# Pre-layernorm attention followed by a top-two mixture-of-experts feed-forward layer

A Trainium2 kernel in raw Bass, and a series of changes to it. Each change is traced through the code, then its result is given.

The kernel runs `B` batches. Each passes through layer norm, 16-head attention over 18 slots, a second layer norm and a loop of `U` expert units. The tensor engine does matmuls and transposes, the scalar engine exponentials, Gelu and PSUM copies, the vector engine norms, row maxima and routing, and the gpsimd engine inverse square roots, low-order residues and expert sums. Each engine has one queue written in program order, and counting semaphores such as `exp_done`, `ln_rstd` and `down_done` order the engines against each other. Work of batch `b + 1` (norm, projection, row maxima) is placed inside the slots and units of batch `b`, and the last `DEFER` down projections of each batch but the last move into the next one. Buffers are reused: `hh` and `hl` are rings of `RING` slots, and `cwb` is a view of the bytes of `wf[:, 0, :]`.

## The inputs

The reference program's inputs, by name, type and shape:

~~~text
L0_attn_x: float32 [4, 512, 128]
L0_attn_Wq: float32 [128, 128]
L0_attn_bq: float32 [128]
L0_attn_Wk: float32 [128, 128]
L0_attn_bk: float32 [128]
L0_ffn_w_gate: float32 [8, 128]
L0_ffn_W1: float32 [8, 128, 512]
L0_ffn_b1: float32 [8, 512]
L0_ffn_W2: float32 [8, 512, 128]
L0_ffn_b2: float32 [8, 128]
~~~

## The kernel

This version passes the check below.

~~~python
from contextlib import ExitStack
import numpy as np
import concourse.bass as bass
from concourse import mybir
ALU = mybir.AluOpType
ACT = mybir.ActivationFunctionType
AX = mybir.AxisListType
F32 = mybir.dt.float32
F16 = mybir.dt.float16
U32 = mybir.dt.uint32
P = 128
WSCALE = 64.0
EPS = 1e-5
def preln_attention_moe(nc, x, wq, bq, wk, bk, w_gate, W1, b1, W2, b2, out):
    B, N, C = x.shape
    H, Dh = 16, C // 16
    E, _, F = W1.shape
    T = N // P
    G = H // 4
    HC = F // P
    RING = 8
    U = E * HC
    SCALE = float(C) ** -0.5
    assert C == P and Dh == 8 and N == 512
    with ExitStack() as ctx:
        def sb(name, shape, dt):
            return ctx.enter_context(nc.sbuf_tensor(name, shape, dt))
        def psum(name, shape, dt):
            return ctx.enter_context(nc.psum_tensor(name, shape, dt))
        def sem(name):
            return ctx.enter_context(nc.semaphore(name))
        ident = sb("ident", [P, P], F32)
        ident16 = sb("ident16", [P, P], F16)
        iota8 = sb("iota8", [P, E], F32)
        iota8i = sb("iota8i", [P, E], mybir.dt.int32)
        neg_half = sb("neg_half", [P, T], F32)
        pick = sb("pick", [2 * E, E, P], F16)
        wqk = sb("wqk", [P, 2 * C], F32)
        bqk = sb("bqk", [P, 2 * C], F32)
        rows = sb("rows", [P, P], F32)
        cols = sb("cols", [P, U + 2 * E], F32)
        b2s = sb("b2s", [P, E], F32)
        wf = sb("wf", [P, 2, U * P], F32)
        wh = sb("wh", [P, 2, U * P], F16)
        wl = sb("wl", [P, 2, U * P], F16)
        xt = sb("xt", [P, 2, T, C], F32)
        stats = sb("stats", [P, 2, T, 6], F32)
        mv = sb("mv", [P, 2, T, 2], F32)
        ve = sb("ve", [P, 2, T], F32)
        rstd = sb("rstd", [P, 2, T], F32)
        xn = sb("xn", [P, 2, T, C], F32)
        xT = sb("xT", [P, N], F32)
        qkf = sb("qkf", [P, T, 2 * C], F32)
        q_aug = sb("q_aug", [P, T, H, 32], F16)
        k_aug = sb("k_aug", [P, T, H, 32], F16)
        v_aug = sb("v_aug", [P, T, H, 32], F32)
        qT0 = sb("qT0", [P, G, N], F16)
        qT1 = sb("qT1", [P, 2, N], F16)
        kT = sb("kT", [P, G, N], F16)
        kTm = sb("kTm", [P, G, 4, N], F16)
        probs = sb("probs", [P, 4, 2, N], F32)
        avs = sb("avs", [P, 2, N], F32)
        rden = sb("rden", [P, 2, T, 4], F32)
        att = sb("att", [P, T, C], F32)
        x1 = sb("x1", [P, T, C], F32)
        x2f = sb("x2f", [P, N], F32)
        x2h = sb("x2h", [P, N], F16)
        x2l = sb("x2l", [P, N], F16)
        nl1 = sb("nl1", [P, T], F32)
        lsh = sb("lsh", [P, T, E], F32)
        gexp = sb("gexp", [P, T, E], F32)
        gsum = sb("gsum", [P, T], F32)
        grec = sb("grec", [P, T], F32)
        gate = sb("gate", [P, T, E], F32)
        top = sb("top", [P, T, 8], F32)
        topi = sb("topi", [P, T, 8], U32)
        topf = sb("topf", [P, T, 2], F32)
        pickd = sb("pickd", [P, 2, T, E], F32)
        cw = sb("cw", [P, T, E], F32)
        cwhl = sb("cwhl", [P, T, 2, E], F16)
        cwT = sb("cwT", [2 * E, N], F16)
        hf = sb("hf", [P, 4, N], F32)
        hh = sb("hh", [P, RING, N], F16)
        hl = sb("hl", [P, RING, N], F16)
        x1_prev = sb("x1_prev", [P, T, C], F32)
        ytmp = sb("ytmp", [P, 2, N], F32)
        accT = sb("accT", [P, N], F32)
        res = sb("res", [P, T, C], F32)
        cwb = wf[:, 0, :].rearrange("p (e n) -> p e n", e=E)
        SM = [psum(f"SM{i}", [P, N], F32) for i in range(2)]
        ST = psum("ST", [P, 2, 2, N], F32)
        AV = psum("AV", [P, N], F32)
        MISC = psum("MISC", [P, N], F32)
        MISC16 = MISC[:, :].bitcast(F16)
        SM16 = [s[:, :].bitcast(F16) for s in SM]
        UP = [ST[:, 0, i, :] for i in range(2)]
        Y = [ST[:, 1, i, :] for i in range(2)]
        s_const = sem("s_const")
        s_w = sem("s_w")
        s_rows = sem("s_rows")
        s_wf = [sem("s_w1"), sem("s_w2")]
        s_rowsT = sem("s_rowsT")
        s_cols = sem("s_cols")
        s_b2s = sem("s_b2s")
        s_wfs = sem("s_wfs")
        s_wh = sem("s_wh")
        s_wl = sem("s_wl")
        x_in = sem("x_in")
        ln_ve = [sem("ln1_ve"), sem("ln2_ve")]
        ln_rstd = [sem("ln1_rstd"), sem("ln2_rstd")]
        ln_done = [sem("ln1_done"), sem("ln2_done")]
        xT_full = sem("xT_full")
        xT_done = sem("xT_done")
        qk_full = sem("qk_full")
        qk_done = sem("qk_done")
        aug_hi = sem("aug_hi")
        aug_lo = sem("aug_lo")
        s_aug0 = sem("s_aug0")
        s_kTm = sem("s_kTm")
        kT_full = sem("kT_full")
        kT_done = sem("kT_done")
        qT_full = sem("qT_full")
        qT_done = sem("qT_done")
        km_in = [sem("km01_in"), sem("km23_in")]
        sm_full = sem("sm_full")
        sm_max = sem("sm_max")
        qr_full = sem("qr_full")
        qr_done = sem("qr_done")
        st_full = sem("st_full")
        exp_done = sem("exp_done")
        av_step = sem("av_step")
        av_done = sem("av_done")
        ot_full = sem("ot_full")
        ot_used = sem("ot_used")
        x1_done = sem("x1_done")
        x2_full = sem("x2_full")
        x2_done = sem("x2_done")
        x2l_done = sem("x2l_done")
        lg_full = sem("lg_full")
        lg_shift = sem("lg_shift")
        gexp_done = sem("gexp_done")
        cw_done = sem("cw_done")
        cwT_full = sem("cwT_full")
        cwT_done = sem("cwT_done")
        cwb_full = sem("cwb_full")
        cwb_done = sem("cwb_done")
        up_full = sem("up_full")
        gelu_done = sem("gelu_done")
        hh_done = sem("hh_done")
        hl_done = sem("hl_done")
        down_done = sem("down_done")
        comb_done = sem("comb_done")
        acc_done = sem("acc_done")
        fT_full = sem("fT_full")
        res_done = sem("res_done")
        x1p_done = sem("x1p_done")
        out_dma = sem("out_dma")
        dve_chain = sem("dve_chain")
        pool_chain = sem("pool_chain")
        SLOTS = 4 * G + 2
        SM_N = 4 * H
        PAIRS = G * 4 * 2
        LAG_DN = 4
        DEFER = 2 * HC
        QR = [-1, 3, 7, 11]
        def lead(b):
            return 16 if b == 0 else 32
        def sm_of_slot(b, s):
            if b == 0:
                starts = list(range(lead(0), SM_N, 4))
            else:
                starts = list(range(32, SM_N, 3)) + [SM_N]
            starts += [SM_N] * (SLOTS + 1)
            return list(range(starts[s], min(starts[s + 1], SM_N)))
        SM_FROM = 3
        def sm_of_unit(u):
            starts = [0]
            while len(starts) <= U:
                u_ = len(starts) - 1
                starts.append(min(starts[-1] + (0 if u_ < SM_FROM else 2 if u_ % 2 and 11 <= u_ < 25 else 1), 32))
            return list(range(starts[u], starts[u + 1])) if u < U else []
        def steps(b):
            return max(U, units_down(b) + LAG_DN)
        def units_down(b):
            return U if b == B - 1 else U - DEFER
        def ot_slot(g):
            return 4 * g + 6 if g < G - 1 else SLOTS - 1
        block = ctx.enter_context(nc.Block())
        @block.sync
        def _(sp):
            sp.dma_start(xt[:, 0, :, :], x[0].rearrange("(t p) c -> p t c", p=P)).then_inc(x_in, 16)
            sp.dma_start(wqk[:, 0:C], wq).then_inc(s_w, 16)
            sp.dma_start(wqk[:, C:2 * C], wk).then_inc(s_w, 16)
            sp.dma_start(bqk[:, 0:C], bq.partition_broadcast(P)).then_inc(s_w, 16)
            sp.dma_start(bqk[:, C:2 * C], bk.partition_broadcast(P)).then_inc(s_w, 16)
            sp.dma_start(wf[:, 0, :].rearrange("p (e h) -> p e h", e=E), W1.rearrange("e d h -> d e h")).then_inc(s_wf[0], 16)
            sp.dma_start(rows[0:U, :], b1.rearrange("e (c h) -> (e c) h", h=P)).then_inc(s_rows, 16)
            sp.dma_start(rows[U:U + E, :], w_gate).then_inc(s_rows, 16)
            sp.dma_start(rows[U + E:U + 2 * E, :], b2).then_inc(s_rows, 16)
            sp.dma_start(wf[:, 1, :].rearrange("p (e c d) -> p e c d", e=E, c=HC),
                         W2.rearrange("e (c p) d -> p e c d", p=P)).then_inc(s_wf[1], 16)
            for b in range(B):
                if b == 0:
                    sp.wait_ge(s_kTm, 1)
                for n in range(2):
                    sp.wait_ge(kT_done, 2 * b + n + 1)
                    gs = slice(2 * n, 2 * n + 2)
                    for j in range(4):
                        sp.dma_start(kTm[32 * j:32 * j + 32, gs, j, :], kT[32 * j:32 * j + 32, gs, :]).then_inc(km_in[n], 16)
                if b >= 2:
                    sp.wait_ge(res_done, b - 1)
                    sp.dma_start(out[b - 2].rearrange("(t p) c -> p t c", p=P), res[:, :, :]).then_inc(out_dma, 16)
                if b + 1 < B:
                    if b >= 1:
                        sp.wait_ge(x1_done, G * b)
                    sp.dma_start(xt[:, (b + 1) % 2, :, :], x[b + 1].rearrange("(t p) c -> p t c", p=P)).then_inc(x_in, 16)
            sp.wait_ge(res_done, B - 1)
            sp.dma_start(out[B - 2].rearrange("(t p) c -> p t c", p=P), res[:, :, :]).then_inc(out_dma, 16)
            sp.wait_ge(res_done, B)
            sp.dma_start(out[B - 1].rearrange("(t p) c -> p t c", p=P), res[:, :, :]).then_inc(out_dma, 16)
            sp.wait_ge(out_dma, 16 * B)
        @block.gpsimd
        def _(pool):
            chain = [0]
            def link(ins):
                chain[0] += 1
                ins.then_inc(pool_chain, 1)
                pool.wait_ge(pool_chain, chain[0])
            def inv_sqrt(b, ln):
                pool.wait_ge(ln_ve[ln], b + 1)
                pool.tensor_tensor(rstd[:, ln, :], ve[:, ln, :], neg_half[:, :], ALU.pow).then_inc(ln_rstd[ln], 1)
            link(pool.memset(ident[:, :], 0.0))
            pool.memset(neg_half[:, :], -0.5).then_inc(s_const, 1)
            pool.affine_select(out=ident[:, :], in_=ident[:, :], compare_op=ALU.not_equal, fill=1.0,
                               base=0, pattern=[[-1, P]], channel_multiplier=1).then_inc(s_const, 1)
            pool.wait_ge(s_const, 2)
            pool.tensor_copy(ident16[:, :], ident[:, :]).then_inc(s_const, 1)
            inv_sqrt(0, 0)
            pool.memset(kTm[:, :, :, :], 0.0).then_inc(s_kTm, 1)
            pool.iota(iota8i[:, :], pattern=[[1, E]], base=0, channel_multiplier=0).then_inc(s_const, 1)
            link(pool.memset(pick[:, :, :], 0.0))
            for half in range(2):
                link(pool.affine_select(out=pick[:, :, :], in_=pick[:, :, :], compare_op=ALU.not_equal, fill=1.0,
                                        base=-half * E, pattern=[[-1, E], [0, P]], channel_multiplier=1))
            for n in range(2):
                pool.wait_ge(s_wh, n + 1)
                pool.tensor_tensor(wl[:, n, :], wf[:, n, :], wh[:, n, :], ALU.subtract).then_inc(s_wl, 1)
            def add_expert(b, e):
                pool.wait_ge(comb_done, E * b + e + 1)
                if e >= 2:
                    pool.wait_ge(acc_done, (E - 1) * b + e - 1)
                pool.tensor_tensor(accT[:, :], accT[:, :], ytmp[:, e % 2, :], ALU.add).then_inc(acc_done, 1)
            for b in range(B):
                if b + 1 < B:
                    inv_sqrt(b + 1, 0)
                inv_sqrt(b, 1)
                if b >= 1:
                    add_expert(b - 1, E - 2)
                for u in range(U):
                    v = b * U + u
                    pool.wait_ge(gelu_done, v + 1)
                    pool.wait_ge(hh_done, v + 1)
                    if v >= RING:
                        pool.wait_ge(down_done, v - RING + 1)
                    pool.tensor_tensor(hl[:, u % RING, :], hf[:, u % 4, :], hh[:, u % RING, :],
                                       ALU.subtract).then_inc(hl_done, 1)
                    if b >= 1 and u == 1:
                        add_expert(b - 1, E - 1)
                    w = u - LAG_DN - 2
                    if b < B - 1 and w >= 0 and w % HC == HC - 1 and w >= HC:
                        add_expert(b, w // HC)
                for e in range((U - LAG_DN - 2) // HC, units_down(b) // HC if b < B - 1 else 0):
                    add_expert(b, e)
                if b + 1 < B:
                    pool.wait_ge(x1_done, G * (b + 1))
                    pool.tensor_copy(x1_prev[:, :, :], x1[:, :, :]).then_inc(x1p_done, 1)
        @block.scalar
        def _(act):
            qv = qkf[:, :, 0:C].rearrange("p t (h d) -> p t h d", d=Dh)
            kv = qkf[:, :, C:2 * C].rearrange("p t (h d) -> p t h d", d=Dh)
            def hi_part(b, n):
                act.wait_ge(qk_done, 2 * (b + 1))
                if b == 0:
                    act.wait_ge(s_aug0, 3)
                dst, src = [(k_aug[:, :, :, 0:8], kv), (k_aug[:, :, :, 8:16], kv), (q_aug[:, :, :, 0:8], qv),
                            (q_aug[:, :, :, 16:24], qv), (v_aug[:, :, :, 0:8], kv)][n]
                act.activation(dst, src, ACT.Copy).then_inc(aug_hi, 1)
            def take_kT(b, n):
                act.wait_ge(kT_full, 2 * b + n + 1)
                act.activation(kT[:, 2 * n:2 * n + 2, :].rearrange("p g n -> p (g n)"), SM16[n],
                               ACT.Copy).then_inc(kT_done, 1)
            def take_qr(b, g):
                act.wait_ge(qr_full, G * b + g + 1)
                act.activation(qT1[:, g % 2, :], MISC16[:, 0:N], ACT.Copy).then_inc(qr_done, 1)
            for n in range(4):
                hi_part(0, n)
            for n in range(2):
                take_kT(0, n)
            hi_part(0, 4)
            for n in range(2):
                act.wait_ge(s_wf[n], 16)
                act.activation(wf[:, n, :], wf[:, n, :], ACT.Copy, scale=WSCALE).then_inc(s_wfs, 1)
                act.wait_ge(s_wfs, n + 1)
                act.activation(wh[:, n, :], wf[:, n, :], ACT.Copy).then_inc(s_wh, 1)
            act.wait_ge(s_rowsT, 1)
            act.activation(cols[:, :], MISC[:, 0:U + 2 * E], ACT.Copy).then_inc(s_cols, 1)
            take_qr(0, 0)
            for b in range(B):
                for s in range(SLOTS):
                    for pr in range(2):
                        if s < 4 * G:
                            n = PAIRS * b + 2 * s + pr
                            act.wait_ge(st_full, n + 1)
                            if n >= 4:
                                act.wait_ge(av_step, (n - 4) // 2 + 1)
                            act.activation(probs[:, n % 4, :, :], ST[:, n % 2, :, :], ACT.Exp, scale=SCALE).then_inc(exp_done, 1)
                        if pr == 0 and s % 4 == 3 and s // 4 + 1 < G:
                            take_qr(b, s // 4 + 1)
                    if s == 4 * G and b + 1 < B:
                        for n in range(2):
                            hi_part(b + 1, n)
                    if s % 4 == 0 and s >= 4:
                        g = s // 4 - 1
                        act.wait_ge(av_step, 4 * (G * b + g + 1))
                        act.activation(avs[:, g % 2, :], AV[:, :], ACT.Copy).then_inc(av_done, 1)
                nxt = b + 1 < B
                if nxt:
                    for n in range(2, 5):
                        hi_part(b + 1, n)
                    for n in range(2):
                        take_kT(b + 1, n)
                act.wait_ge(x2_full, b + 1)
                act.activation(x2h[:, :], MISC[:, :], ACT.Copy).then_inc(x2_done, 1)
                act.activation(x2f[:, :], MISC[:, :], ACT.Copy).then_inc(x2_done, 1)
                act.wait_ge(lg_shift, b + 1)
                act.activation(gexp[:, :, :], lsh[:, :, :], ACT.Exp).then_inc(gexp_done, 1)
                for u in range(U):
                    v = b * U + u
                    act.wait_ge(up_full, v + 1)
                    if v >= 4:
                        act.wait_ge(hl_done, v - 3)
                    act.activation(hf[:, u % 4, :], UP[u % 2], ACT.Gelu, bias=cols[:, u:u + 1],
                                   scale=1.0 / WSCALE).then_inc(gelu_done, 1)
                    if nxt and u == U - 4:
                        take_qr(b + 1, 0)
                    e = u - 8
                    if 0 <= e < E:
                        act.wait_ge(cwb_full, E * b + e + 1)
                        if e == 0 and b >= 1:
                            act.wait_ge(comb_done, E * b)
                        act.activation(cwb[:, e, :], MISC[:, :], ACT.Copy, scale=1.0 / WSCALE).then_inc(cwb_done, 1)
        @block.vector
        def _(dve):
            chain = [0]
            def link(ins):
                chain[0] += 1
                ins.then_inc(dve_chain, 1)
                dve.wait_ge(dve_chain, chain[0])
            def ln_moments(ln, src):
                for t in range(T):
                    last = dve.bn_stats(stats[:, ln, t, :], src[:, t, :])
                link(last)
                for t in range(T):
                    last = dve.bn_aggr(mv[:, ln, t, :], stats[:, ln, t, :])
                link(last)
                dve.tensor_scalar(ve[:, ln, :], mv[:, ln, :, 1], EPS, None, ALU.add).then_inc(ln_ve[ln], 1)
            def ln_apply(b, ln, src):
                dve.wait_ge(ln_rstd[ln], b + 1)
                for t in range(T):
                    dve.tensor_scalar(xn[:, ln, t, :], src[:, t, :], mv[:, ln, t, 0:1], rstd[:, ln, t:t + 1],
                                      ALU.subtract, ALU.mult).then_inc(ln_done[ln], 1)
            def add_bias(b, n):
                dve.wait_ge(qk_full, 2 * b + n + 1)
                dve.tensor_tensor(qkf[:, 2 * n:2 * n + 2, :], SM[n][:, :].rearrange("p (t c) -> p t c", t=2),
                                  bqk[:, :].unsqueeze(1).broadcast_to([P, 2, 2 * C]), ALU.add).then_inc(qk_done, 1)
            def lo_part(b, n):
                dve.wait_ge(aug_hi, 5 * b + 2 * n + 1)
                dst, hi, c0 = [(k_aug[:, :, :, 16:24], k_aug[:, :, :, 0:8], C),
                               (q_aug[:, :, :, 8:16], q_aug[:, :, :, 0:8], 0)][n]
                dve.tensor_tensor(dst, qkf[:, :, c0:c0 + C].rearrange("p t (h d) -> p t h d", d=Dh), hi,
                                  ALU.subtract).then_inc(aug_lo, 1)
            def take_qT(b, n):
                dve.wait_ge(qT_full, 2 * b + n + 1)
                dve.tensor_copy(qT0[:, 2 * n:2 * n + 2, :].rearrange("p g n -> p (g n)"), SM16[n]).then_inc(qT_done, 1)
            def row_max(b, m):
                dve.wait_ge(sm_full, SM_N * b + m + 1)
                dve.tensor_reduce(q_aug[:, m % 4, m // 4, 24:25], SM[m % 2][:, :], AX.X, ALU.max,
                                  negate=True).then_inc(sm_max, 1)
            def first_row_max(m):
                dve.wait_ge(sm_full, m + 2)
                t = m % 4
                dve.tensor_reduce(q_aug[:, t:t + 2, m // 4, 24], ST[:, m // 2 % 2, :, :], AX.X, ALU.max,
                                  negate=True).then_inc(sm_max, 2)
            def take_xT(b):
                dve.wait_ge(xT_full, b + 1)
                dve.tensor_copy(xT[:, :], SM[0][:, :]).then_inc(xT_done, 1)
            def combine(b, e):
                dve.wait_ge(down_done, b * U + HC * (e + 1))
                dve.wait_ge(cwb_done, E * b + e + 1)
                if b + e == 0:
                    dve.wait_ge(s_b2s, 2)
                if e == 0 and b >= 1:
                    dve.wait_ge(fT_full, b)
                if e >= 3:
                    dve.wait_ge(acc_done, (E - 1) * b + e - 2)
                dst = accT[:, :] if e == 0 else ytmp[:, e % 2, :]
                dve.scalar_tensor_tensor(out=dst, in0=Y[e % 2], scalar=b2s[:, e:e + 1],
                                         in1=cwb[:, e, :], op0=ALU.add, op1=ALU.mult).then_inc(comb_done, 1)
                if b == B - 1 and e >= 1:
                    dve.wait_ge(comb_done, E * b + e + 1)
                    dve.tensor_tensor(accT[:, :], accT[:, :], ytmp[:, e % 2, :], ALU.add).then_inc(acc_done, 1)
            def finish(b):
                dve.wait_ge(fT_full, b + 1)
                if b >= 1:
                    dve.wait_ge(out_dma, 16 * b)
                if b + 1 < B:
                    dve.wait_ge(x1p_done, b + 1)
                src = x1_prev if b + 1 < B else x1
                dve.tensor_tensor(res[:, :, :], src[:, :, :], MISC[:, :].rearrange("p (t c) -> p t c", t=T),
                                  ALU.add).then_inc(res_done, 1)
            link(dve.memset(q_aug[:, :, :, :].rearrange("p t h r -> p (t h r)").bitcast(U32), 0))
            dve.memset(k_aug[:, :, :, :].rearrange("p t h r -> p (t h r)").bitcast(U32), 0).then_inc(s_aug0, 1)
            dve.wait_ge(x_in, 16)
            ln_moments(0, xt[:, 0, :, :])
            dve.memset(k_aug[:, :, :, 24:25], 1.0).then_inc(s_aug0, 1)
            ln_apply(0, 0, xt[:, 0, :, :])
            take_xT(0)
            link(dve.memset(v_aug[:, :, :, :], 0.0))
            dve.memset(v_aug[:, :, :, 8:9], 1.0).then_inc(s_aug0, 1)
            dve.wait_ge(s_w, 64)
            for n in range(2):
                add_bias(0, n)
            for n in range(2):
                lo_part(0, n)
            for n in range(2):
                take_qT(0, n)
            for m in range(0, lead(0), 2):
                first_row_max(m)
            dve.wait_ge(s_const, 4)
            dve.tensor_copy(iota8[:, :], iota8i[:, :]).then_inc(s_b2s, 1)
            dve.wait_ge(s_cols, 1)
            dve.tensor_scalar(b2s[:, :], cols[:, U + E:U + 2 * E], WSCALE, None, ALU.mult).then_inc(s_b2s, 1)
            for b in range(B):
                nxt = b + 1 < B
                for s in range(SLOTS):
                    for m in sm_of_slot(b, s):
                        row_max(b, m)
                    if nxt and s == 11:
                        dve.wait_ge(x_in, 16 * (b + 2))
                        ln_moments(0, xt[:, (b + 1) % 2, :, :])
                    if nxt and s == 12:
                        ln_apply(b + 1, 0, xt[:, (b + 1) % 2, :, :])
                    if nxt and s == 13:
                        take_xT(b + 1)
                    if nxt and s in (15, 16):
                        add_bias(b + 1, s - 15)
                    if nxt and s == 16:
                        lo_part(b + 1, 0)
                    for g in range(G):
                        if s == ot_slot(g):
                            dve.wait_ge(ot_full, G * b + g + 1)
                            ot = MISC[:, :].rearrange("p (t j r) -> p t j r", t=T, r=32)
                            link(dve.reciprocal(rden[:, g % 2, :, :], ot[:, :, :, 8]))
                            cols_g = slice(32 * g, 32 * g + 32)
                            dve.tensor_tensor(att[:, :, cols_g].rearrange("p t (j d) -> p t j d", d=Dh),
                                              ot[:, :, :, 0:8],
                                              rden[:, g % 2, :, :].unsqueeze(3).broadcast_to([P, T, 4, Dh]),
                                              ALU.mult).then_inc(ot_used, 1)
                            dve.wait_ge(ot_used, G * b + g + 1)
                            if b >= 1 and g == 0:
                                dve.wait_ge(x1p_done, b)
                            dve.tensor_tensor(x1[:, :, cols_g], xt[:, b % 2, :, cols_g], att[:, :, cols_g],
                                              ALU.add).then_inc(x1_done, 1)
                dve.wait_ge(x1_done, G * (b + 1))
                ln_moments(1, x1)
                ln_apply(b, 1, x1)
                if nxt:
                    lo_part(b + 1, 1)
                if b >= 1:
                    combine(b - 1, E - 2)
                dve.wait_ge(x2_done, 2 * (b + 1))
                dve.tensor_tensor(x2l[:, :], x2f[:, :], x2h[:, :], ALU.subtract).then_inc(x2l_done, 1)
                dve.wait_ge(lg_full, b + 1)
                lg = MISC[:, 0:T * E].rearrange("p (t e) -> p t e", e=E)
                def per_tile(a):
                    return a.unsqueeze(2).broadcast_to([P, T, E])
                link(dve.tensor_reduce(nl1[:, :], lg, AX.X, ALU.max))
                dve.tensor_tensor(lsh[:, :, :], lg, per_tile(nl1[:, :]), ALU.subtract).then_inc(lg_shift, 1)
                if nxt:
                    for n in range(2):
                        take_qT(b + 1, n)
                for u in range(steps(b) + 1):
                    if u < U:
                        v = b * U + u
                        dve.wait_ge(gelu_done, v + 1)
                        if v >= RING:
                            dve.wait_ge(down_done, v - RING + 1)
                        dve.tensor_copy(hh[:, u % RING, :], hf[:, u % 4, :]).then_inc(hh_done, 1)
                    if u == 0:
                        dve.wait_ge(gexp_done, b + 1)
                        link(dve.tensor_reduce(gsum[:, :], gexp[:, :, :], AX.X, ALU.add))
                        link(dve.reciprocal(grec[:, :], gsum[:, :]))
                        link(dve.tensor_tensor(gate[:, :, :], gexp[:, :, :], per_tile(grec[:, :]), ALU.mult))
                    if u == 1:
                        for t in range(T):
                            last = dve.max(top[:, t, :], gate[:, t, :])
                        link(last)
                        for t in range(T):
                            last = dve.max_index(topi[:, t, :], top[:, t, :], gate[:, t, :])
                        link(last)
                    if u == 2:
                        link(dve.tensor_copy(topf[:, :, :], topi[:, :, 0:2]))
                        for r in range(2):
                            last = dve.tensor_tensor(pickd[:, r, :, :], iota8[:, :].unsqueeze(1).broadcast_to([P, T, E]),
                                                     per_tile(topf[:, :, r]), ALU.is_equal)
                        link(last)
                    if u == 3:
                        link(dve.tensor_tensor(pickd[:, 0, :, :], pickd[:, 0, :, :], pickd[:, 1, :, :], ALU.add))
                        link(dve.tensor_tensor(cw[:, :, :], gate[:, :, :], pickd[:, 0, :, :], ALU.mult))
                        link(dve.tensor_copy(cwhl[:, :, 0, :], cw[:, :, :]))
                        dve.tensor_tensor(cwhl[:, :, 1, :], cw[:, :, :], cwhl[:, :, 0, :], ALU.subtract).then_inc(cw_done, 1)
                    if u == 7:
                        dve.wait_ge(cwT_full, b + 1)
                        dve.tensor_copy(cwT[:, :], MISC16[0:2 * E, 0:N]).then_inc(cwT_done, 1)
                    if b >= 1 and u == 1:
                        combine(b - 1, E - 1)
                    if b >= 1 and u == 5:
                        finish(b - 1)
                    if nxt:
                        for m in sm_of_unit(u):
                            row_max(b + 1, m)
                    w = u - LAG_DN - 1
                    if 0 <= w < units_down(b) and w % HC == HC - 1:
                        combine(b, w // HC)
            finish(B - 1)
        @block.tensor
        def _(pe):
            def turn_x(b):
                for t in range(T):
                    pe.wait_ge(ln_done[0], T * b + t + 1)
                    last = pe.transpose(SM[0][:, P * t:P * t + P], xn[:, 0, t, :], ident[:, :])
                last.then_inc(xT_full, 1)
            def project(b, t):
                pe.wait_ge(xT_done, b + 1)
                mm = pe.matmul(SM[t // 2][:, 256 * (t % 2):256 * (t % 2) + 256], xT[:, P * t:P * t + P],
                               wqk[:, :], start=True, stop=True)
                if t % 2:
                    mm.then_inc(qk_full, 1)
            def turn_k(b, n):
                pe.wait_ge(aug_hi, 5 * b + 2)
                pe.wait_ge(aug_lo, 2 * b + 1)
                for g in (2 * n, 2 * n + 1):
                    for t in range(T):
                        last = pe.transpose(SM16[n][:, N * (g % 2) + P * t:N * (g % 2) + P * t + P],
                                            k_aug[:, t, 4 * g:4 * g + 4, :].rearrange("p h r -> p (h r)"), ident16[:, :])
                last.then_inc(kT_full, 1)
            def turn_q(b, n):
                pe.wait_ge(aug_hi, 5 * b + 4)
                pe.wait_ge(aug_lo, 2 * b + 2)
                pe.wait_ge(kT_done, 2 * b + n + 1)
                for g in (2 * n, 2 * n + 1):
                    for t in range(T):
                        last = pe.transpose(SM16[n][:, N * (g % 2) + P * t:N * (g % 2) + P * t + P],
                                            q_aug[:, t, 4 * g:4 * g + 4, :].rearrange("p h r -> p (h r)"), ident16[:, :])
                last.then_inc(qT_full, 1)
            def score_max(b, m):
                if m % 32 == 0 or (b == 0 and m == lead(0)):
                    pe.wait_ge(km_in[m // 32], 64 * (b + 1))
                if m == 0 or (b == 0 and m == lead(0)):
                    pe.wait_ge(qT_done, 2 * (b + 1))
                if m >= 2:
                    pe.wait_ge(sm_max, SM_N * b + m - 1)
                h = m // 4
                pe.matmul(SM[m % 2][:, :], qT0[:, h // 4, P * (m % 4):P * (m % 4) + P], kTm[:, h // 4, h % 4, :],
                          start=True, stop=True).then_inc(sm_full, 1)
            def first_score_max(m):
                if m == 0:
                    pe.wait_ge(kT_done, 1)
                    pe.wait_ge(qT_done, 1)
                if m >= 4:
                    pe.wait_ge(sm_max, m - 2)
                rows_h = slice(32 * (m // 4), 32 * (m // 4) + 32)
                for t in (m % 4, m % 4 + 1):
                    pe.matmul(ST[:, m // 2 % 2, t % 2, :], qT0[rows_h, 0, P * t:P * t + P], kT[rows_h, 0, :],
                              start=True, stop=True).then_inc(sm_full, 1)
            def turn_qr(b, g):
                pe.wait_ge(sm_max, SM_N * b + 16 * (g + 1))
                if g >= 2:
                    pe.wait_ge(ot_used, G * b + g - 1)
                if g == 0 and b >= 1:
                    pe.wait_ge(cwb_done, E * b)
                for t in range(T):
                    last = pe.transpose(MISC16[:, P * t:P * t + P],
                                        q_aug[:, t, 4 * g:4 * g + 4, :].rearrange("p h r -> p (h r)"), ident16[:, :])
                last.then_inc(qr_full, 1)
            def score_pair(b, s, pr):
                g, c = s // 4, s % 4
                n = PAIRS * b + 2 * s + pr
                if n >= 2:
                    pe.wait_ge(exp_done, n - 1)
                if s == 0 and b >= 1:
                    pe.wait_ge(gelu_done, U * b) if pr == 0 else pe.wait_ge(comb_done, E * b - DEFER // HC)
                if c == 0:
                    pe.wait_ge(qr_done, G * b + g + 1)
                for k in (2 * pr, 2 * pr + 1):
                    mm = pe.matmul(ST[:, n % 2, k % 2, :], kTm[:, g, k, P * c:P * c + P], qT1[:, g % 2, :],
                                   start=True, stop=True)
                mm.then_inc(st_full, 1)
            def values(b, s):
                g, c = s // 4, s % 4
                if c == 0 and G * b + g >= 1:
                    pe.wait_ge(av_done, G * b + g)
                for j in range(4):
                    pe.wait_ge(exp_done, PAIRS * b + 2 * s + j // 2 + 1)
                    last = pe.matmul(AV[32 * j:32 * j + 32, :], v_aug[:, c, 4 * g + j, :],
                                     probs[:, (2 * s + j // 2) % 4, j % 2, :], start=(c == 0), stop=(c == T - 1))
                last.then_inc(av_step, 1)
            def turn_out(b, g):
                pe.wait_ge(av_done, G * b + g + 1)
                if g >= 1:
                    pe.wait_ge(ot_used, G * b + g)
                if g + 2 <= G:
                    pe.wait_ge(qr_done, G * b + g + 2)
                for t in range(T):
                    last = pe.transpose(MISC[:, P * t:P * t + P], avs[:, g % 2, P * t:P * t + P], ident[:, :])
                last.then_inc(ot_full, 1)
            def turn_sum(b):
                pe.wait_ge(acc_done, (E - 1) * (b + 1))
                if b + 1 < B:
                    pe.wait_ge(lg_shift, b + 2)
                for t in range(T):
                    last = pe.transpose(MISC[:, P * t:P * t + P], accT[:, P * t:P * t + P], ident[:, :])
                last.then_inc(fT_full, 1)
            pe.wait_ge(s_const, 3)
            turn_x(0)
            pe.wait_ge(s_w, 64)
            for t in range(T):
                project(0, t)
            for n in range(2):
                turn_k(0, n)
            for n in range(2):
                turn_q(0, n)
            pe.wait_ge(s_rows, 48)
            pe.transpose(MISC[:, 0:U + 2 * E], rows[0:U + 2 * E, :], ident[0:U + 2 * E, 0:U + 2 * E]).then_inc(s_rowsT, 1)
            for m in range(0, lead(0), 2):
                first_score_max(m)
            pe.wait_ge(s_cols, 1)
            turn_qr(0, 0)
            def down(b, w):
                e, c = w // HC, w % HC
                v = b * U + w
                pe.wait_ge(hh_done, v + 1)
                if c == 0 and e >= 2:
                    pe.wait_ge(comb_done, E * b + e - 1)
                ws = slice(P * w, P * w + P)
                pe.matmul(Y[e % 2], wh[:, 1, ws], hh[:, w % RING, :], start=(c == 0), stop=False)
                pe.matmul(Y[e % 2], wl[:, 1, ws], hh[:, w % RING, :], start=False, stop=False)
                pe.wait_ge(hl_done, v + 1)
                pe.matmul(Y[e % 2], wh[:, 1, ws], hl[:, w % RING, :], start=False, stop=(c == HC - 1)).then_inc(down_done, 1)
            for b in range(B):
                nxt = b + 1 < B
                for s in range(SLOTS):
                    sm = sm_of_slot(b, s)
                    for m in sm[0:1]:
                        score_max(b, m)
                    if nxt and s == SLOTS - 1:
                        turn_k(b + 1, 0)
                    for g in range(G):
                        if s == ot_slot(g):
                            turn_out(b, g)
                    if s < 4 * G:
                        score_pair(b, s, 0)
                    for m in sm[1:2]:
                        score_max(b, m)
                    if s < 4 * G:
                        score_pair(b, s, 1)
                    for m in sm[2:3]:
                        score_max(b, m)
                    for m in sm[3:4]:
                        score_max(b, m)
                    if s in QR:
                        turn_qr(b, QR.index(s))
                    if nxt and s == 15:
                        project(b + 1, 2)
                        project(b + 1, 3)
                    if 1 <= s <= 4 * G:
                        values(b, s - 1)
                    for m in sm[4:]:
                        score_max(b, m)
                    if nxt and s == 13:
                        turn_x(b + 1)
                    if nxt and s == 14:
                        project(b + 1, 0)
                        project(b + 1, 1)
                if b >= 1:
                    for w in range(U - DEFER, U - DEFER + 3):
                        down(b - 1, w)
                if nxt:
                    turn_k(b + 1, 1)
                if b >= 1:
                    for w in range(U - DEFER + 3, U - 3):
                        down(b - 1, w)
                for t in range(T):
                    pe.wait_ge(ln_done[1], T * b + t + 1)
                    last = pe.transpose(MISC[:, P * t:P * t + P], xn[:, 1, t, :], ident[:, :])
                last.then_inc(x2_full, 1)
                if nxt:
                    for n in range(2):
                        turn_q(b + 1, n)
                pe.wait_ge(x2_done, 2 * (b + 1))
                for t in range(T):
                    last = pe.matmul(MISC[:, E * t:E * t + E], x2f[:, P * t:P * t + P], cols[:, U:U + E],
                                     start=True, stop=True)
                last.then_inc(lg_full, 1)
                if b == 0:
                    pe.wait_ge(s_wl, 2)
                for u in range(steps(b)):
                    if u < U:
                        v = b * U + u
                        if u >= 2:
                            pe.wait_ge(gelu_done, v - 1)
                        w = slice(P * u, P * u + P)
                        pe.matmul(UP[u % 2], wh[:, 0, w], x2h[:, :], start=True, stop=False)
                        pe.matmul(UP[u % 2], wl[:, 0, w], x2h[:, :], start=False, stop=False)
                        if u == 0:
                            pe.wait_ge(x2l_done, b + 1)
                        pe.matmul(UP[u % 2], wh[:, 0, w], x2l[:, :], start=False, stop=True).then_inc(up_full, 1)
                    if u == 7:
                        pe.wait_ge(cw_done, b + 1)
                        if b >= 1:
                            pe.wait_ge(res_done, b)
                        for t in range(T):
                            last = pe.transpose(MISC16[0:2 * E, P * t:P * t + P],
                                                cwhl[:, t, :, :].rearrange("p a e -> p (a e)"), ident16[:, :])
                        last.then_inc(cwT_full, 1)
                    e = u - 8
                    if 0 <= e < E:
                        if e == 0:
                            pe.wait_ge(cwT_done, b + 1)
                        else:
                            pe.wait_ge(cwb_done, E * b + e)
                        pe.matmul(MISC[:, :], pick[:, e, :], cwT[:, :], start=True, stop=True).then_inc(cwb_full, 1)
                    if b >= 1 and u == 1:
                        for w in range(U - 3, U):
                            down(b - 1, w)
                    if b >= 1 and u == 5:
                        turn_sum(b - 1)
                    sm = sm_of_unit(u) if nxt else []
                    for m in sm[0:1]:
                        score_max(b + 1, m)
                    if nxt and u == U - 4:
                        turn_qr(b + 1, 0)
                    if 0 <= u - LAG_DN < units_down(b):
                        down(b, u - LAG_DN)
                    for m in sm[1:]:
                        score_max(b + 1, m)
            turn_sum(B - 1)
_INS = ["L0_attn_x", "L0_attn_Wq", "L0_attn_bq", "L0_attn_Wk", "L0_attn_bk",
        "L0_ffn_w_gate", "L0_ffn_W1", "L0_ffn_b1", "L0_ffn_W2", "L0_ffn_b2"]
def kernel(**inputs):
    import concourse.bacc as bacc
    from concourse.bass_utils import run_bass_kernel_spmd
    nc = bacc.Bacc("TRN2", target_bir_lowering=False, num_devices=1)
    arrays, args = {}, []
    for name in _INS:
        a = np.ascontiguousarray(inputs[name])
        arrays[name] = a
        args.append(nc.dram_tensor(name, a.shape, mybir.dt.from_np(a.dtype), kind="ExternalInput").ap())
    args.append(nc.dram_tensor("out", inputs["L0_attn_x"].shape, F32, kind="ExternalOutput").ap())
    preln_attention_moe(nc, *args)
    r = run_bass_kernel_spmd(nc, [arrays], core_ids=[0])
    return r.results[0]["out"]
~~~

## The check

Each version is built for the chip and then run in the instruction-level simulator with its race detector on. The run must end, and the outputs must be finite and agree with the reference within bounds. A version can fail by a data race (a PSUM bank conflict among them), a semaphore race, a deadlock, NaN or inf, wrong values, a read of memory that it has not written, or a refusal by the build. The simulator fills memory that was never written with NaN and refuses most reads of bytes that still belong to an earlier tile.

## Change 1, to the kernel above

~~~diff
--- before.py
+++ after.py
@@ -172,6 +172,11 @@
                 starts = list(range(32, SM_N, 3)) + [SM_N]
             starts += [SM_N] * (SLOTS + 1)
             return list(range(starts[s], min(starts[s + 1], SM_N)))
+        W_CHUNKS = 16
+        def w_chunk(i):
+            half = W_CHUNKS // 2
+            w = U * P // half
+            return i // half, slice(w * (i % half), w * (i % half) + w)
         SM_FROM = 3
         def sm_of_unit(u):
             starts = [0]
@@ -243,15 +248,21 @@
                 link(pool.affine_select(out=pick[:, :, :], in_=pick[:, :, :], compare_op=ALU.not_equal, fill=1.0,
                                         base=-half * E, pattern=[[-1, E], [0, P]], channel_multiplier=1))
             for n in range(2):
-                pool.wait_ge(s_wh, n + 1)
-                pool.tensor_tensor(wl[:, n, :], wf[:, n, :], wh[:, n, :], ALU.subtract).then_inc(s_wl, 1)
+                pool.wait_ge(s_wf[n], 16)
+                pool.tensor_scalar(wf[:, n, :], wf[:, n, :], WSCALE, None, ALU.mult).then_inc(s_wfs, 1)
+            for i in range(W_CHUNKS):
+                n, cs = w_chunk(i)
+                pool.wait_ge(s_wh, i + 1)
+                pool.tensor_tensor(wl[:, n, cs], wf[:, n, cs], wh[:, n, cs], ALU.subtract).then_inc(s_wl, 1)
+                if i == 10 and B > 1:
+                    inv_sqrt(1, 0)
             def add_expert(b, e):
                 pool.wait_ge(comb_done, E * b + e + 1)
                 if e >= 2:
                     pool.wait_ge(acc_done, (E - 1) * b + e - 1)
                 pool.tensor_tensor(accT[:, :], accT[:, :], ytmp[:, e % 2, :], ALU.add).then_inc(acc_done, 1)
             for b in range(B):
-                if b + 1 < B:
+                if 1 <= b < B - 1:
                     inv_sqrt(b + 1, 0)
                 inv_sqrt(b, 1)
                 if b >= 1:
@@ -297,11 +308,6 @@
             for n in range(2):
                 take_kT(0, n)
             hi_part(0, 4)
-            for n in range(2):
-                act.wait_ge(s_wf[n], 16)
-                act.activation(wf[:, n, :], wf[:, n, :], ACT.Copy, scale=WSCALE).then_inc(s_wfs, 1)
-                act.wait_ge(s_wfs, n + 1)
-                act.activation(wh[:, n, :], wf[:, n, :], ACT.Copy).then_inc(s_wh, 1)
             act.wait_ge(s_rowsT, 1)
             act.activation(cols[:, :], MISC[:, 0:U + 2 * E], ACT.Copy).then_inc(s_cols, 1)
             take_qr(0, 0)
@@ -316,6 +322,10 @@
                             act.activation(probs[:, n % 4, :, :], ST[:, n % 2, :, :], ACT.Exp, scale=SCALE).then_inc(exp_done, 1)
                         if pr == 0 and s % 4 == 3 and s // 4 + 1 < G:
                             take_qr(b, s // 4 + 1)
+                    if b == 0 and s < W_CHUNKS:
+                        n, cs = w_chunk(s)
+                        act.wait_ge(s_wfs, n + 1)
+                        act.activation(wh[:, n, cs], wf[:, n, cs], ACT.Copy).then_inc(s_wh, 1)
                     if s == 4 * G and b + 1 < B:
                         for n in range(2):
                             hi_part(b + 1, n)
~~~

The scaling of `wf` moves to the gpsimd engine, the `wh` and `wl` passes are split into `W_CHUNKS` pieces, with the `wh` pieces interleaved into the first batch's attention slots, and `inv_sqrt(1, 0)` moves among the `wl` pieces. Two things are to be checked: whether `inv_sqrt(1, 0)` is reached without a circular wait, and whether the tensor engine's `s_wl` wait covers every piece of `wl` it reads.

On gpsimd, `inv_sqrt(1, 0)` follows piece 10 and waits for `ln_ve[0]` at 2, which the vector engine raises in slot 11 of batch 0. Piece 10 needs `s_wh` at 11, raised by scalar slots 0 to 10; both increments of `s_wfs` stand ahead of every `wl` piece in the gpsimd queue. Through slot 11 no engine waits on a later gpsimd instruction: `ln_apply(b + 1, 0, ...)` stands in vector slot 12 and `turn_x(b + 1)` in tensor slot 13. The wait is met, and scalar slots 11 to 15 then feed the last five pieces.

`s_wl` now counts 16 pieces, so `pe.wait_ge(s_wl, 2)` alone covers two. Behind all 16, however, gpsimd runs `inv_sqrt(0, 1)`, which raises `ln_rstd[1]`. `ln_apply(0, 1, x1)` waits for it, and the tensor engine waits on `ln_done[1]` before the expert matmuls. The Trainium skill's GPSIMD Engine Reference says a core starts its next instruction after finishing its share of the current one, and completion joins all eight cores. Every `wl` piece, and the `wh` piece it waited for, is therefore written before those matmuls.

Verdict: it passes the check.

Result: the version passed the check.

## Change 2, on top of change 1

~~~diff
--- before.py
+++ after.py
@@ -723,7 +723,7 @@
                                      start=True, stop=True)
                 last.then_inc(lg_full, 1)
                 if b == 0:
-                    pe.wait_ge(s_wl, 2)
+                    pe.wait_ge(s_wl, W_CHUNKS)
                 for u in range(steps(b)):
                     if u < U:
                         v = b * U + u
~~~

The tensor engine's wait on `s_wl` before the first batch's expert matmuls now uses the threshold `W_CHUNKS` in place of 2. Two things are to be checked: whether `s_wl` can reach `W_CHUNKS` without needing work queued behind this wait, and whether every read of `wf[:, 0, :]` for `wl` is ordered before the writes of `cwb`, which shares its bytes.

The gpsimd loop raises `s_wl` once per piece, 16 times, and `W_CHUNKS` is 16. Piece `i` waits for `s_wh` at `i + 1`, raised in scalar slot `i` of batch 0 after that slot's two `st_full` counts. Those come from `score_pair` in tensor slots 0 to 15, ahead of this wait in the tensor queue. Between pieces 10 and 11 gpsimd needs `ln_ve[0]` at 2, from vector slot 11, fed by tensor slots up to 11. That raises `ln_rstd[0]` to 2, releases vector slot 12 and lets `turn_x(1)` in tensor slot 13 run. Everything needed for 16 stands before the wait.

Pieces 0 to 7 read `wf[:, 0, :]`: the scalar engine for `wh`, then gpsimd for `wl` once `s_wh` shows the `wh` piece done. A count of 16 thus means both readers have finished. The scalar engine writes `cwb[:, e, :]` in batch 0 only after `cwb_full` reaches `e + 1`, raised by the `pick[:, e, :]` matmul at `u` equal to `e + 8`, which is behind the wait. No `cwb` write can overtake a read.

Verdict: it passes the check.

Result: the version passed the check.

## Change 3, to the kernel above

~~~diff
--- before.py
+++ after.py
@@ -18,7 +18,7 @@
     T = N // P
     G = H // 4
     HC = F // P
-    RING = 8
+    RING = 12
     U = E * HC
     SCALE = float(C) ** -0.5
     assert C == P and Dh == 8 and N == 512
@@ -93,6 +93,7 @@
         MISC = psum("MISC", [P, N], F32)
         MISC16 = MISC[:, :].bitcast(F16)
         SM16 = [s[:, :].bitcast(F16) for s in SM]
+        Q16 = [SM16, [ST[:, 1, i, :].bitcast(F16) for i in range(2)]]
         UP = [ST[:, 0, i, :] for i in range(2)]
         Y = [ST[:, 1, i, :] for i in range(2)]
         s_const = sem("s_const")
@@ -116,6 +117,7 @@
         aug_hi = sem("aug_hi")
         aug_lo = sem("aug_lo")
         s_aug0 = sem("s_aug0")
+        s_aug_v = sem("s_aug_v")
         s_kTm = sem("s_kTm")
         kT_full = sem("kT_full")
         kT_done = sem("kT_done")
@@ -148,6 +150,7 @@
         gelu_done = sem("gelu_done")
         hh_done = sem("hh_done")
         hl_done = sem("hl_done")
+        hl_last = sem("hl_last")
         down_done = sem("down_done")
         comb_done = sem("comb_done")
         acc_done = sem("acc_done")
~~~

`RING`, the number of slots in `hh` and `hl`, goes from 8 to 12, and a view list `Q16` and two semaphores, `s_aug_v` and `hl_last`, are declared. Two things are to be checked: whether each slot `u % RING` is overwritten only after its last `down` read, across batches included, and whether the enlarged `hh` and `hl` fit in SBUF with the other tensors.

Each `cwb[:, e, :]` holds the 512 columns of `MISC`, so `HC` is 4, and with `E` = 8, as the name `iota8` of a `[P, E]` tensor indicates, `U` is 32. Unit `u` from 12 on reuses the slot of `u - 12`, and `down_done` at `v - RING + 1` includes that unit's `down`.

Across batches 32 is no multiple of 12. Units 24 to 31 of batch `b - 1` hold slots 0 to 7, and units 0 to 7 rewrite them at distance 8, beyond that wait. Both writers also wait for `gelu_done` at `v + 1`, hence for the unit's up matmuls. Tensor order puts downs 24 to 28 before the unit loop and 29 to 31 at `u == 1`, ahead of up matmuls 5 to 7. The Trainium skill's TensorE page has matmuls complete in program order, so those reads are over. Slots 8 to 11 last held units 20 to 23, inside the awaited count.

`hh` and `hl` grow from 8 to 12 KiB per partition each. All tensors sum to about 198 KiB, under the 208 KiB usable in the skill's SBUF page. `Q16` is only a view.

Verdict: it passes the check.

Result: the version passed the check.

## Change 4, to the kernel above

~~~diff
--- before.py
+++ after.py
@@ -251,7 +251,7 @@
                     pool.wait_ge(acc_done, (E - 1) * b + e - 1)
                 pool.tensor_tensor(accT[:, :], accT[:, :], ytmp[:, e % 2, :], ALU.add).then_inc(acc_done, 1)
             for b in range(B):
-                if b + 1 < B:
+                if 1 <= b < B - 1:
                     inv_sqrt(b + 1, 0)
                 inv_sqrt(b, 1)
                 if b >= 1:
~~~

The gpsimd loop's call `inv_sqrt(b + 1, 0)` is now guarded by `1 <= b < B - 1`, so it is no longer made at `b` equal to 0. Two things are to be checked: whether `ln_ve[1]` can reach the count that `inv_sqrt(0, 1)` awaits, and whether `ln_rstd[0]` reaches 2, with batch 1's `rstd` written, for `ln_apply(1, 0, ...)`.

At `b` equal to 0 the guard `1 <= b < B - 1` is false, so the first gpsimd call in the loop is `inv_sqrt(0, 1)`, which waits for `ln_ve[1]` at 1. The vector engine raises it in `ln_moments(1, x1)`, after all 18 slots of batch 0. Slot 12 of that loop holds `ln_apply(b + 1, 0, ...)`, since the store of `out[B - 2]` implies a `B` of at least 2, and it waits for `ln_rstd[0]` at 2.

`ln_rstd[0]` stands at 1, from `inv_sqrt(0, 0)` before the loop. Any further increment would come from a call at `b` of 1 or more, queued behind `inv_sqrt(0, 1)`. The circle closes: gpsimd waits for the vector engine to leave its slots, and the vector engine waits in slot 12 for gpsimd. The tensor engine then stops in slot 13, where `turn_x(1)` needs `ln_done[0]` at 5 and it is 4.

A second fault lies behind this: no call computes batch 1's first `rstd` at all. The circular wait is met first, so no normalisation with old values is reached.

Verdict: it deadlocks.

Result: the version deadlocked.

~~~text
DeadlockException: Deadlock detected!
simulate(): machine quiescent with 26 timeline(s) still parked — deadlock:
  core 0 I-146: parked on SemWait { wait: SyncWait { sync_type: semaphore, id: 113, ant_name: Some("ln2_ve"), wait_mode: sem_ge_imm, wait_value: Some(1), wait_reg: None }, receive_overhead_ns: 35 }
  core 0 I-148: parked on DeviceAcquire { device: Engine { engine: Pool, component: WAIT_STAGE }, role: OTHER, parts: DeviceParts { mask: 65535, mode: 0 } }
  core 0 I-1893: parked on SemWait { wait: SyncWait { sync_type: semaphore, id: 114, ant_name: Some("ln1_rstd"), wait_mode: sem_ge_imm, wait_value: Some(2), wait_reg: None }, receive_overhead_ns: 7 }
  core 0 I-1894: parked on DeviceAcquire { device: Engine { engine: DVE, component: WAIT_STAGE }, role: OTHER, parts: DeviceParts { mask: 65535, mode: 0 } }
[cut]
~~~
